# A change to a kernel

A Trainium2 kernel in Tile for eight cores. Each change is traced through the code before it is run; then its result is given, and at the end why.

## The inputs

From the reference program:

~~~python
kernel_name = 'mk_adaln_d1_jaxref_r8_ed7e6e'
~~~

The reference program's inputs, by name, type and shape, before any split over the cores:

~~~text
L0_attn_x: bfloat16 [16, 512, 128]
L0_attn_norm_g: bfloat16 [128]
L0_attn_norm_b: bfloat16 [128]
L0_attn_f_Win: bfloat16 [512, 128]
L0_attn_f_convw: bfloat16 [256, 1, 4]
L0_attn_f_convb: bfloat16 [256]
L0_attn_f_Wx: bfloat16 [40, 256]
L0_attn_f_Wdt: bfloat16 [256, 8]
L0_attn_f_bdt: bfloat16 [256]
L0_attn_f_Alog: bfloat16 [256, 16]
L0_attn_f_D: bfloat16 [256]
L0_attn_f_Wout: bfloat16 [128, 256]
L0_attn_b_Win: bfloat16 [512, 128]
L0_attn_b_convw: bfloat16 [256, 1, 4]
L0_attn_b_convb: bfloat16 [256]
L0_attn_b_Wx: bfloat16 [40, 256]
L0_attn_b_Wdt: bfloat16 [256, 8]
L0_attn_b_bdt: bfloat16 [256]
L0_attn_b_Alog: bfloat16 [256, 16]
L0_attn_b_D: bfloat16 [256]
L0_attn_b_Wout: bfloat16 [128, 256]
L0_ffn_gate_w: bfloat16 [128, 8]
L0_ffn_ew1: bfloat16 [8, 128, 256]
L0_ffn_ew2: bfloat16 [8, 128, 256]
L0_ffn_ew3: bfloat16 [8, 256, 128]
L0_ffn_sw1: bfloat16 [128, 256]
L0_ffn_sw2: bfloat16 [128, 256]
L0_ffn_sw3: bfloat16 [256, 128]
L0_c: bfloat16 [16, 128]
L0_wmod: bfloat16 [128, 768]
~~~

## The kernel

This version passes the check below.

~~~python
import concourse.bass as bass
import concourse.tile as tile
from concourse import mybir
F32 = mybir.dt.float32
BF = mybir.dt.bfloat16
ALU = mybir.AluOpType
ACT = mybir.ActivationFunctionType
ET = mybir.EngineType
PSUM = bass.MemoryType.PSUM
SH = ("core_a", "core_b", "hbm")
DIRS = ("f", "b")
LA = 22
NH = 3
ND = 6
def input_shard_spec():
    return {"L0_attn_x": (SH, None, None), "L0_c": (SH, None)}
def kernel(tc, ins, outs):
    with (
        tc.tile_pool(name="cst", bufs=1) as cst,
        tc.tile_pool(name="wk", bufs=2) as wk,
        tc.tile_pool(name="pb", bufs=3, space=PSUM) as pbp,
        tc.tile_pool(name="py", bufs=2, space=PSUM) as pyp,
        tc.tile_pool(name="pa", bufs=1, space=PSUM) as pap,
        tc.tile_pool(name="pm", bufs=2, space=PSUM) as pmp,
        tc.tile_pool(name="dr", bufs=1, space=bass.MemoryType.DRAM) as drp,
        tc.manual_schedule(engines={ET.Activation, ET.DVE, ET.Pool, ET.PE}),
    ):
        body(tc, ins, outs, cst, wk, pbp, pyp, pap, pmp, drp)
def body(tc, ins, outs, cst, wk, pbp, pyp, pap, pmp, drp):
    nc = tc.nc
    out = outs[0]
    nd = ins["L0_attn_x"]
    V, S, P, PE = nc.vector, nc.scalar, nc.gpsimd, nc.tensor
    def pm(dtype=F32, n=512):
        return pmp.tile([128, n], dtype, name="pm", tag="pm")
    def pb_(dtype=F32, n=512):
        return pbp.tile([128, n], dtype, name="pb", tag="pb")
    def pa_():
        return pap.tile([128, 512], F32, name="pa")
    xs = [cst.tile([128, 4, 128], BF, name=f"xs{b}") for b in range(2)]
    def load_x(eng, b):
        eng.dma_start(xs[b][:].rearrange("p (c j) d -> p c j d", c=2), nd[b].rearrange("(c p j) d -> p c j d", c=2, p=128))
    cT = cst.tile([128, 2], BF, name="cT")
    nc.sync.dma_start(cT[:], ins["L0_c"][:, :].rearrange("b k -> k b"))
    load_x(nc.sync, 0)
    wmod = cst.tile([128, 768], BF, name="wmod")
    S.dma_start(wmod[:], ins["L0_wmod"][:, :])
    W = {}
    def load_win(eng, z):
        p = f"L0_attn_{z}_"
        w = W[z] = {}
        w["Win"] = cst.tile([128, 4, 128], BF, name=f"Win{z}")
        eng.dma_start(w["Win"][:], ins[p + "Win"][:, :].rearrange("(c e) d -> e c d", e=128))
        sm = w["sm"] = cst.tile([128, 2, 23], BF, name=f"sm{z}")
        eng.dma_start(sm[:, :, 0:4], ins[p + "convw"][:, :, :].rearrange("(h p) o j -> p h (o j)", p=128))
    def load_w(eng, z, skip):
        if not skip:
            load_win(eng, z)
        p = f"L0_attn_{z}_"
        w = W[z]
        sm = w["sm"]
        eng.dma_start(sm[:, :, 4:5], ins[p + "convb"][:].rearrange("(h p o) -> p h o", p=128, o=1))
        w["Wx"] = cst.tile([40, 256], BF, name=f"Wx{z}")
        eng.dma_start(w["Wx"][:], ins[p + "Wx"][:, :])
        w["Wdt"] = cst.tile([128, 2, 8], BF, name=f"Wdt{z}")
        eng.dma_start(w["Wdt"][:], ins[p + "Wdt"][:, :].rearrange("(h p) r -> p h r", p=128))
        eng.dma_start(sm[:, :, 5:6], ins[p + "bdt"][:].rearrange("(h p o) -> p h o", p=128, o=1))
        eng.dma_start(sm[:, :, 6:7], ins[p + "D"][:].rearrange("(h p o) -> p h o", p=128, o=1))
        eng.dma_start(sm[:, :, 7:23], ins[p + "Alog"][:, :].rearrange("(h p) n -> p h n", p=128))
    ngb = cst.tile([128, 2], BF, name="ngb")
    load_w(nc.sync, "f", 0)
    P.dma_start(ngb[:, 0:1], ins["L0_attn_norm_g"][:].rearrange("(p o) -> p o", o=1))
    P.dma_start(ngb[:, 1:2], ins["L0_attn_norm_b"][:].rearrange("(p o) -> p o", o=1))
    load_x(nc.sync, 1)
    ones = cst.tile([128, 4], BF, name="ones")
    V.memset(ones[:], 1.0)
    one32 = cst.tile([128, 1], F32, name="one32")
    V.memset(one32[:], 1.0)
    idb = cst.tile([128, 128], BF, name="idb")
    idf = cst.tile([128, 128], F32, name="idf")
    def diag(o, i, n):
        P.affine_select(
            out=o, in_=i.unsqueeze(2).to_broadcast([128, n, 128]), pattern=[[0, n], [-1, 128]],
            base=0, channel_multiplier=1, compare_op=ALU.is_equal, fill=0.0)
    diag(idb[:].unsqueeze(1), ones[:, 0:1], 1)
    mhalf = cst.tile([128, 8], F32, name="mhalf")
    V.memset(mhalf[:], -0.5)
    ngf = cst.tile([128, 2], F32, name="ngf")
    xnT = [cst.tile([128, 518], BF, name=f"xnT{b}") for b in range(2)]
    for b in range(2):
        P.memset(xnT[b][:, 0:3], 0.0)
        P.memset(xnT[b][:, 515:518], 0.0)
    one_r = cst.tile([1, 128], BF, name="one_r")
    V.memset(one_r[:], 1.0)
    inc_r = cst.tile([1, 384], BF, name="inc_r")
    V.memset(inc_r[:], 0.0)
    V.memset(inc_r[:, 128:256], 1.0)
    sc = cst.tile([128, 2], F32, name="sc")
    S.activation(sc[:], mhalf[:, 0:2], ACT.Silu)
    S.activation(sc[:], cT[:], ACT.Silu)
    load_win(S, "b")
    load_w(nc.sync, "b", 1)
    s2 = cst.tile([128, 2, 2], BF, name="s2")
    scb = [cst.tile([128, 2, 128], BF, name=f"scb{b}") for b in range(2)]
    mod = cst.tile([128, 2, 768], F32, name="mod")
    def mod_s():
        V.tensor_copy(s2[:, 0], sc[:])
        V.tensor_tensor(out=s2[:, 1], in0=sc[:], in1=s2[:, 0], op=ALU.subtract)
        for b in range(2):
            V.tensor_copy(scb[b][:], s2[:, :, b].unsqueeze(2).to_broadcast([128, 2, 128]))
    def mod_mm(b, q, pool=pm):
        ps = pool()
        PE.matmul(ps[:, 0:384], lhsT=one_r[:], rhs=inc_r[:], start=True, stop=False)
        for i in range(2):
            PE.matmul(ps[:, 0:384], lhsT=scb[b][:, i, :], rhs=wmod[:, q * 384:(q + 1) * 384], start=False, stop=(i == 1))
        S.activation(mod[:, b, q * 384:(q + 1) * 384], ps[:, 0:384], ACT.Copy)
    def M(b, i):
        return mod[:, b, i * 128:(i + 1) * 128]
    def bc4(b, i):
        return M(b, i).unsqueeze(1).to_broadcast([128, 4, 128])
    def gates():
        g = mod[:].rearrange("p b (i d) -> p b i d", i=6)[:, :, 2::3, :]
        sg = wk.tile([128, 2, 2, 128], F32, name="sg", tag="xsT", bufs=2)
        ng = wk.tile([128, 2, 2, 128], F32, name="ng", tag="xsT", bufs=2)
        V.tensor_scalar(out=sg[:], in0=g, scalar1=0.0, scalar2=2.0, op0=ALU.is_ge, op1=ALU.mult)
        V.tensor_scalar(out=ng[:], in0=g, scalar1=-1.0, scalar2=0.25, op0=ALU.mult, op1=ALU.max)
        V.tensor_tensor(out=ng[:], in0=ng[:], in1=g, op=ALU.max)
        V.scalar_tensor_tensor(out=g, in0=sg[:], scalar=-1.0, in1=ng[:], op0=ALU.add, op1=ALU.mult)
    def stats(src, nj=4):
        st = wk.tile([128, 4, 6], F32, name="st")
        mv = wk.tile([128, 4, 2], F32, name="mv")
        rs = wk.tile([128, 4], F32, name="rs")
        for j in range(nj):
            V.bn_stats(out=st[:, j, :], in_=src[:, j, :])
        for j in range(nj):
            V.bn_aggr(out=mv[:, j, :], in_=st[:, j, :])
        V.tensor_scalar_add(rs[:, 0:nj], mv[:, 0:nj, 1], 1e-5)
        P.tensor_tensor(out=rs[:, 0:nj], in0=rs[:, 0:nj], in1=mhalf[:, 0:nj], op=ALU.pow)
        return mv, rs
    def apply(dst, src, b, isc, ish, mv, rs, nj=4):
        for j in range(nj):
            V.scalar_tensor_tensor(out=dst[:, j, :], in0=src[:, j, :], scalar=mv[:, j, 0:1], in1=M(b, isc), op0=ALU.subtract, op1=ALU.mult)
        for j in range(nj):
            V.scalar_tensor_tensor(out=dst[:, j, :], in0=dst[:, j, :], scalar=rs[:, j:j + 1], in1=M(b, ish), op0=ALU.mult, op1=ALU.add)
    xg = [cst.tile([128, 4, 128], F32, name=f"xg{b}") for b in range(2)]
    hs = {}
    sts = {}
    def norm1s(b):
        sts[b] = stats(xs[b])
    def norm1a(b):
        h = hs[b] = wk.tile([128, 4, 128], F32, name="h")
        apply(h, xs[b], b, 1, 0, *sts[b])
        sts[b] = stats(h)
    def norm2a(b):
        h = hs[b]
        xh = wk.tile([128, 4, 128], BF, name="xh", bufs=1)
        mv, rs = sts[b]
        for j in range(4):
            V.tensor_scalar(out=xh[:, j, :], in0=h[:, j, :], scalar1=mv[:, j, 0:1], scalar2=rs[:, j:j + 1], op0=ALU.subtract, op1=ALU.mult)
        sts[b, 0] = xh
    def norm2t(b):
        ps = sts[b, 1] = pm(BF)
        for j in range(4):
            PE.transpose(ps[:, j * 128:(j + 1) * 128], sts[b, 0][:, j, :], idb[:])
    def norm2b(b):
        S.activation(
            xnT[b][:, 3:515].rearrange("d (c p j) -> d c j p", c=2, j=2),
            sts[b, 1][:].rearrange("d (c j p) -> d c j p", c=2, j=2), ACT.Identity, scale=ngf[:, 0:1], bias=ngf[:, 1:2])
    def norm_x(b):
        P.tensor_tensor(out=xg[b][:], in0=hs[b][:], in1=bc4(b, 2), op=ALU.mult)
        P.tensor_tensor(out=xg[b][:], in0=xg[b][:], in1=xs[b][:], op=ALU.add)
    def prep_s(z):
        smf = W[z]["smf"] = cst.tile([128, 2, 23], F32, name=f"smf{z}")
        V.tensor_copy(smf[:, :, 0:5], W[z]["sm"][:, :, 0:5])
    def prep_s2(z):
        V.tensor_copy(W[z]["smf"][:, :, 5:23], W[z]["sm"][:, :, 5:23])
    def prep_d(z):
        w = W[z]
        for hf in range(2):
            dw = w["dw", hf] = wk.tile([128, 4, 128], BF, name="dw")
            diag(dw[:], w["smf"][:, hf, 0:4], 4)
    def prep_w(z):
        w = W[z]
        WT = w["WT"] = cst.tile([128, 2, 4, 128], BF, name=f"WT{z}")
        for hf in range(2):
            ps = pb_()
            for j in range(4):
                PE.matmul(ps[:, j * 128:(j + 1) * 128], lhsT=w["Win"][:, hf, :], rhs=w["dw", hf][:, j, :], start=True, stop=True)
            S.activation(WT[:, hf], ps[:].rearrange("p (j e) -> p j e", j=4), ACT.Copy)
    def prep_x(z):
        w = W[z]
        ps = pm(BF)
        for hf in range(2):
            PE.transpose(ps[:, hf * 40:(hf + 1) * 40], w["Wx"][:, hf * 128:(hf + 1) * 128], idb[0:40, 0:40])
        for hf in range(2):
            PE.transpose(ps[0:8, 128 + hf * 128:256 + hf * 128], w["Wdt"][:, hf, :], idb[:])
        WxT = w["WxT"] = cst.tile([128, 2, 40], BF, name=f"WxT{z}")
        WdT = w["WdT"] = cst.tile([8, 256], BF, name=f"WdT{z}")
        S.activation(WxT[:].rearrange("p h r -> p (h r)"), ps[:, 0:80], ACT.Copy)
        S.activation(WdT[:], ps[0:8, 128:384], ACT.Copy)
        ps = pm(BF)
        for hf in range(2):
            PE.transpose(ps[:, hf * 128:(hf + 1) * 128], w["Win"][:, 2 + hf, :], idb[:])
        WzT = w["WzT"] = cst.tile([128, 256], BF, name=f"WzT{z}")
        S.activation(WzT[:], ps[:, 0:256], ACT.Copy)
    def prep_D(z):
        dD = W[z]["dD"] = cst.tile([128, 2, 128], BF, name=f"dD{z}")
        diag(dD[:], W[z]["smf"][:, :, 6], 2)
    def prep_wout(z):
        w = W[z]
        Wout = cst.tile([128, 256], BF, name=f"Wout{z}")
        nc.sync.dma_start(Wout[:], ins[f"L0_attn_{z}_Wout"][:, :])
        ps = pm(BF)
        for hf in range(2):
            PE.transpose(ps[:, hf * 128:(hf + 1) * 128], Wout[:, hf * 128:(hf + 1) * 128], idb[:])
        WoT = cst.tile([128, 256], BF, name=f"WoT{z}")
        S.activation(WoT[:], ps[:, 0:256], ACT.Copy)
        w["WoG"] = [cst.tile([128, 2, 128], BF, name=f"WoG{z}{b}") for b in range(2)]
        for b in range(2):
            P.tensor_tensor(out=w["WoG"][b][:], in0=WoT[:].rearrange("p (h d) -> p h d", h=2),
                            in1=M(b, 2).unsqueeze(1).to_broadcast([128, 2, 128]), op=ALU.mult)
    u = [[cst.tile([128, 2, 512], BF, name=f"u{b}{zi}") for zi in range(2)] for b in range(2)]
    zs = [[cst.tile([128, 2, 512], BF, name=f"zs{b}{zi}") for zi in range(2)] for b in range(2)]
    def in_u(b, zi, hf, pool=pm):
        w = W[DIRS[zi]]
        ps = pool()
        for j in range(4):
            s = j if zi == 0 else 6 - j
            PE.matmul(ps[:], lhsT=w["WT"][:, hf, j, :], rhs=xnT[b][:, s:s + 512], start=(j == 0), stop=(j == 3))
        S.activation(u[b][zi][:, hf], ps[:], ACT.Silu, bias=w["smf"][:, hf, 4:5])
    def in_z(b, zi, hf, pool=pm):
        w = W[DIRS[zi]]
        ps = pool()
        PE.matmul(ps[:], lhsT=w["WzT"][:, hf * 128:(hf + 1) * 128], rhs=xnT[b][:, 3:515], start=True, stop=True)
        S.activation(zs[b][zi][:, hf], ps[:], ACT.Silu)
    dts = {}
    Bg = {}
    Cg = {}
    Cbt = {}
    xds = {}
    A = [cst.tile([128, 2, 16], F32, name=f"A{zi}") for zi in range(2)]
    cdr = drp.tile([2, 2, 16, 512], BF, name="cdr")
    def xproj(b, zi):
        w = W[DIRS[zi]]
        uu = u[b][zi]
        ps = pm()
        for hf in range(2):
            PE.matmul(ps[0:40, :], lhsT=w["WxT"][:, hf, :], rhs=uu[:, hf, :], start=(hf == 0), stop=(hf == 1))
        xds[b, zi, 1] = ps
        ps = xds[b, zi, 2] = pa_()
        for tt in range(4):
            for hf in range(2):
                PE.matmul(ps[:, tt * 32:(tt + 1) * 32], lhsT=uu[:, hf, tt * 128:(tt + 1) * 128],
                          rhs=w["WxT"][:, hf, 8:40], start=(hf == 0), stop=(hf == 1))
    def xproj_e(b, zi):
        xd = xds[b, zi] = wk.tile([40, 512], BF, name="xd")
        V.tensor_copy(xd[:], xds[b, zi, 1][0:40, :])
        nc.sync.dma_start(cdr[zi, b], xd[24:40, :])
        ps = xds[b, zi, 2]
        pv = ps[:, 0:128].rearrange("p (t n) -> p t n", t=4)
        bg = Bg[b, zi] = wk.tile([128, 4, 4, 4], BF, name="Bg")
        V.tensor_copy(bg[:].rearrange("p g t n -> p t g n"), pv[:, :, 0:16].rearrange("p t (g n) -> p t g n", g=4))
        cg = Cg[b, zi] = wk.tile([128, 4, 4], BF, name="Cg")
        V.tensor_copy(cg[:], pv[:, :, 16::4])
    def cpath(b, zi, g):
        return (b, zi) != (0, 0) or g >= 2
    def load_C(b, zi, g):
        Cb = Cbt[b, zi, g] = cst.tile([128, 4, 512], BF, name="Cb", tag="Cb", bufs=4)
        f = 1 if cpath(b, zi, g) else 0
        nc.sync.dma_start(Cb[:, f:4], cdr[zi, b, 4 * g + f:4 * g + 4].unsqueeze(0).to_broadcast([128, 4 - f, 512]))
    def dtproj(b, zi, hf):
        w = W[DIRS[zi]]
        if hf == 0:
            dts[b, zi] = cst.tile([128, 2, 512], F32, name="dt", tag="dt", bufs=3)
        ps = pm()
        PE.matmul(ps[:], lhsT=w["WdT"][:, hf * 128:(hf + 1) * 128], rhs=xds[b, zi][0:8, :], start=True, stop=True)
        S.activation(dts[b, zi][:, hf], ps[:], ACT.Softplus, bias=w["smf"][:, hf, 5:6])
    dgt = {}
    duT = {}
    pys = {}
    a_t = {}
    b_t = {}
    hh_t = {}
    units = [(b, zi, hf, 0, 512) for b in range(2) for zi in range(2) for hf in range(2)]
    units[-1:] = [(1, 1, 1, 256, 512), (1, 1, 1, 0, 256)]
    NK = 16 * len(units)
    T = []
    for k in range(NK):
        T.append(0.0 if k == 0 else T[-1] + (units[(k - 1) // 16][4] - units[(k - 1) // 16][3]) / 512)
    kp = [[cst.tile([128, 16], F32, name=f"kp{b}{hf}") for hf in range(2)] for b in range(2)]
    zdr = drp.tile([5, 128, 128, 16], BF, name="zdr")
    def zero_diag():
        zt = cst.tile([128, 128, 16], BF, name="dgt", tag="dgt", bufs=ND)
        V.memset(zt[:], 0.0)
        for g in (4, 0, 1, 2, 3):
            nc.sync.dma_start(zdr[g], zt[:])
    def diag_bc(b, zi, g):
        t = cst.tile([128, 128, 16], BF, name="dgt", tag="dgt", bufs=ND)
        src = (Bg[b, zi][:, g] if g < 4 else Cg[b, zi][:]).rearrange("p t n -> p (t n)")
        if (b, zi) == (0, 0) and g < 4:
            tv = t[:].rearrange("p e r -> p (e r)").rearrange("p (r e) -> p r e", r=16)
            diag(tv, src, 16)
            dgt[b, zi, g] = lambda tt, q, tv=tv: tv[:, tt * 4 + q, :]
        else:
            dgt[b, zi, g] = lambda tt, q, t=t: t[:, :, tt * 4 + q]
            base = zdr[g]
            dd = bass.AP(tensor=base.tensor, offset=base.offset, ap=[[129 * 16, 128], [1, 16]])
            nc.sync.dma_start(dd, src)
            nc.sync.dma_start(t[:], zdr[g])
    def prep_unit(b, zi, hf):
        du = duT[b, zi, hf, 0] = wk.tile([128, 512], BF, name="du", bufs=1)
        (V if (b, zi, hf) == (0, 0, 0) else P).tensor_tensor(out=du[:], in0=dts[b, zi][:, hf], in1=u[b][zi][:, hf], op=ALU.mult)
    def prep_unit_t(b, zi, hf, eng=None):
        du = duT[b, zi, hf, 0]
        ps = pm(BF)
        for tt in range(4):
            PE.transpose(ps[:, tt * 128:(tt + 1) * 128], du[:, tt * 128:(tt + 1) * 128], idb[:])
        t = duT[b, zi, hf] = wk.tile([128, 512], BF, name="duT")
        if eng is V:
            V.tensor_copy(t[:], ps[:])
        else:
            S.activation(t[:], ps[:], ACT.Copy)
    def loc(k):
        ui, n = divmod(k, 16)
        b, zi, hf, lo, hi = units[ui]
        return ui, n, b, zi, hf, lo, hi, n // 4, n % 4
    def emit_a(k):
        ui, n, b, zi, hf, lo, hi, g, q = loc(k)
        if k >= NK - 16:
            return
        t = cst.tile([128, 512], BF, name="a", tag="a", bufs=LA + 2)
        a_t[k] = t[:, lo:hi]
        if lo:
            a_t[k + 16] = t[:, 0:lo]
        S.activation(t[:], dts[b, zi][:, hf], ACT.Exp, scale=A[zi][:, hf, n:n + 1])
    def pb_mm(k):
        ui, n, b, zi, hf, lo, hi, g, q = loc(k)
        w = hi - lo
        if w == 512 or n % 2 == 0:
            b_t["t"] = pb_()
        off = 0 if w == 512 else n % 2 * 256
        pb = b_t[k] = b_t["t"][:, off:off + w]
        for tt in range(lo // 128, hi // 128):
            PE.matmul(pb[:, tt * 128 - lo:(tt + 1) * 128 - lo], lhsT=duT[b, zi, hf][:, tt * 128:(tt + 1) * 128], rhs=dgt[b, zi, g](tt, q), start=True, stop=True)
    def scan(k):
        ui, n, b, zi, hf, lo, hi, g, q = loc(k)
        w = hi - lo
        if q == 0:
            hh_t[ui, g, 0] = wk.tile([128, 512], BF, name="hq")
            dst = hh_t[ui, g, 0][:, :w]
        else:
            if q == 1:
                hh_t[ui, g] = wk.tile([128, 3, 512], BF, name="hh", bufs=NH)
            dst = hh_t[ui, g][:, q - 1, :w]
        a, pb = a_t[k], b_t[k]
        if zi == 0:
            V.tensor_tensor_scan(out=dst, data0=a, data1=pb, initial=0.0, op0=ALU.mult, op1=ALU.add)
        else:
            ini = 0.0 if hi == 512 else kp[b][hf][:, n:n + 1]
            V.tensor_tensor_scan(out=dst[:, ::-1], data0=a[:, ::-1], data1=pb[:, ::-1], initial=ini, op0=ALU.mult, op1=ALU.add)
    def carry(k):
        ui, n, b, zi, hf, lo, hi, g, q = loc(k)
        if lo == 256:
            if q == 0:
                P.tensor_copy(kp[b][hf][:, n:n + 1], hh_t[ui, g, 0][:, 0:1])
            elif q == 3:
                P.tensor_copy(kp[b][hf][:, n - 2:n + 1], hh_t[ui, g][:, :, 0])
    def c_trans(k):
        ui, n, b, zi, hf, lo, hi, g, q = loc(k)
        w = hi - lo
        if n == 0:
            pys[ui] = pyp.tile([128, 512], F32, name="py")
            PE.matmul(pys[ui][:, :w], lhsT=W[DIRS[zi]]["dD"][:, hf, :], rhs=u[b][zi][:, hf, lo:hi], start=True, stop=False, skip_group_check=True)
        hqT = hh_t[ui, g, 1] = wk.tile([128, 512], BF, name="hqT")
        if not cpath(b, zi, g):
            P.tensor_tensor(out=hqT[:, :w], in0=hh_t[ui, g, 0][:, :w], in1=Cbt[b, zi, g][:, 0, lo:hi], op=ALU.mult)
            return
        ps = pm(BF)
        for tt in range(w // 128):
            PE.transpose(ps[:, tt * 128:(tt + 1) * 128], hh_t[ui, g, 0][:, tt * 128:(tt + 1) * 128], idb[:])
        S.activation(hqT[:, :w], ps[:, :w], ACT.Copy)
    def c_mm(k):
        ui, n, b, zi, hf, lo, hi, g, q = loc(k)
        w = hi - lo
        hqT = hh_t[ui, g, 1]
        if not cpath(b, zi, g):
            PE.matmul(pys[ui][:, :w], lhsT=idb[:], rhs=hqT[:, :w], start=False, stop=False, skip_group_check=True)
            return
        for tt in range(w // 128):
            PE.matmul(pys[ui][:, tt * 128:(tt + 1) * 128], lhsT=hqT[:, tt * 128:(tt + 1) * 128], rhs=dgt[b, zi, 4](lo // 128 + tt, g), start=False, stop=False, skip_group_check=True)
    def h_c(k):
        ui, n, b, zi, hf, lo, hi, g, q = loc(k)
        w = hi - lo
        if q == 3 and k < NK - 1:
            hh_t[ui, g, 2] = wk.tile([128, 3, 512], BF, name="hc")
        if k == NK - 2:
            hh_t[ui, g, 2] = wk.tile([128, 3, 512], BF, name="hc")
            i0, i1, eng = 0, 2, V
        elif k == NK - 1:
            i0, i1, eng = 2, 3, V
        elif q == 3:
            i0, i1, eng = 0, 3, P
        else:
            return
        eng.tensor_tensor(out=hh_t[ui, g, 2][:, i0:i1, :w], in0=hh_t[ui, g][:, i0:i1, :w], in1=Cbt[b, zi, g][:, 1 + i0:1 + i1, lo:hi], op=ALU.mult)
    def n_sum(k, ii=range(3)):
        ui, n, b, zi, hf, lo, hi, g, q = loc(k)
        w = hi - lo
        for i in ii:
            PE.matmul(pys[ui][:, :w], lhsT=idb[:], rhs=hh_t[ui, g, 2][:, i, :w], start=False, stop=(g == 3 and i == 2), skip_group_check=True)
    def fin_unit(ui):
        b, zi, hf, lo, hi = units[ui]
        V.tensor_tensor(out=zs[b][zi][:, hf, lo:hi], in0=zs[b][zi][:, hf, lo:hi], in1=pys[ui][:, :hi - lo], op=ALU.mult)
    acc_bf = [cst.tile([128, 4, 128], BF, name=f"acc{b}") for b in range(2)]
    gw = cst.tile([128, 8], BF, name="gw")
    w1 = cst.tile([128, 9, 256], BF, name="w1")
    w2 = cst.tile([128, 9, 256], BF, name="w2")
    w3 = cst.tile([128, 9, 2, 128], BF, name="w3")
    EX = (8, 0, 1, 2, 3, 4, 5, 6, 7)
    def load_moe():
        e = nc.sync
        e.dma_start(gw[:], ins["L0_ffn_gate_w"][:, :])
        e.dma_start(w1[:, 8, :], ins["L0_ffn_sw1"][:, :])
        e.dma_start(w2[:, 8, :], ins["L0_ffn_sw2"][:, :])
        e.dma_start(w3[:, 8, :, :], ins["L0_ffn_sw3"][:, :].rearrange("(k h) d -> h k d", h=128))
        e.dma_start(w1[:, 0:8, :], ins["L0_ffn_ew1"][:, :, :].rearrange("e d h -> d e h"))
        e.dma_start(w2[:, 0:8, :], ins["L0_ffn_ew2"][:, :, :].rearrange("e d h -> d e h"))
        for kk in range(2):
            e.dma_start(w3[:, 0:8, kk, :], ins["L0_ffn_ew3"][:, kk * 128:(kk + 1) * 128, :].rearrange("e h d -> h e d"))
    sl_n = [0]
    def sl_ring():
        i = sl_n[0] % 7
        sl_n[0] += 1
        return u[0][i // 2][:, i % 2] if i < 4 else wk.tile([128, 512], BF, name="sl", bufs=3)[:]
    class Post:
        def __init__(self, b, c):
            self.b, self.c = b, c
            self.sl, self.x2 = {}, {}
        def bc(self, i, n=2):
            return M(self.b, i).unsqueeze(1).to_broadcast([128, n, 128])
        def outproj(self):
            b, c = self.b, self.c
            ps = self.ps = pm()
            for j in range(2):
                for zi, z in enumerate(DIRS):
                    for hf in range(2):
                        PE.matmul(ps[:, j * 128:(j + 1) * 128], lhsT=zs[b][zi][:, hf, c * 256 + j:(c + 1) * 256:2], rhs=W[z]["WoG"][b][:, hf, :],
                                  start=(zi == 0 and hf == 0), stop=(zi == 1 and hf == 1))
        def add_x1(self):
            x1 = self.x1 = xg[self.b][:, 2 * self.c:2 * self.c + 2]
            V.tensor_tensor(out=x1, in0=x1, in1=self.ps[:, 0:256].rearrange("p (j d) -> p j d", j=2), op=ALU.add)
            self.st = stats(x1, 2)
        def norm(self):
            h2 = self.h2 = wk.tile([128, 2, 128], F32, name="h2", tag="h")
            apply(h2, self.x1, self.b, 4, 3, *self.st, nj=2)
            self.h2b = wk.tile([128, 2, 128], BF, name="h2b")
            P.tensor_copy(self.h2b[:], h2[:])
        def trans(self, pool=None):
            ps = self.ps = (pool or pm)()
            for j in range(2):
                PE.transpose(ps[:, j * 128:(j + 1) * 128], self.h2[:, j, :], idf[:])
        def evac(self):
            self.hT = wk.tile([128, 256], BF, name="hT")
            S.activation(self.hT[:], self.ps[:, 0:256], ACT.Copy)
        def low(self):
            self.lT = wk.tile([128, 256], BF, name="lT", bufs=1)
            V.tensor_tensor(out=self.lT[:], in0=self.ps[:, 0:256], in1=self.hT[:], op=ALU.subtract)
        def logits(self):
            ps = self.ps2 = pm()
            for j in range(2):
                PE.matmul(ps[:, j * 8:(j + 1) * 8], lhsT=self.hT[:, j * 128:(j + 1) * 128], rhs=gw[:], start=True, stop=False)
                PE.matmul(ps[:, j * 8:(j + 1) * 8], lhsT=self.lT[:, j * 128:(j + 1) * 128], rhs=gw[:], start=False, stop=True)
        def gate_a(self):
            lg = self.lg = wk.tile([128, 2, 8], F32, name="lg", bufs=1)
            V.tensor_copy(lg[:].rearrange("p j e -> p (j e)"), self.ps2[:, 0:16])
            mx = self.mx = wk.tile([128, 2, 8], F32, name="mx", bufs=1)
            for j in range(2):
                V.max(out=mx[:, j, :], in_=lg[:, j, :])
            th = self.th = wk.tile([128, 2], F32, name="th", bufs=1)
            V.tensor_tensor(out=th[:], in0=mx[:, :, 0], in1=mx[:, :, 1], op=ALU.subtract)
            S.activation(th[:], th[:], ACT.Tanh, scale=0.5)
        def gate_b(self):
            lg, mx, th = self.lg, self.mx, self.th
            wg = self.wg = wk.tile([128, 2, 8], F32, name="wg")
            p2 = wk.tile([128, 2], F32, name="p2", bufs=1)
            m1 = wk.tile([128, 2, 8], F32, name="m1", bufs=1)
            m2 = wk.tile([128, 2, 8], F32, name="m2", bufs=1)
            b8 = lambda t: t.unsqueeze(2).to_broadcast([128, 2, 8])
            V.tensor_tensor(out=m1[:], in0=lg[:], in1=b8(mx[:, :, 0]), op=ALU.is_ge)
            V.tensor_tensor(out=m2[:], in0=lg[:], in1=b8(mx[:, :, 1]), op=ALU.is_ge)
            V.tensor_scalar(out=p2[:], in0=th[:], scalar1=-0.5, scalar2=0.5, op0=ALU.mult, op1=ALU.add)
            V.tensor_tensor(out=m1[:], in0=m1[:], in1=b8(th[:]), op=ALU.mult)
            V.tensor_tensor(out=m2[:], in0=m2[:], in1=b8(p2[:]), op=ALU.mult)
            V.tensor_tensor(out=wg[:], in0=m1[:], in1=m2[:], op=ALU.add)
            self.dg = {}
            self.xsT = wk.tile([128, 8, 256], BF, name="xsT", bufs=2)
        def route_d(self, j):
            dg = self.dg[j] = wk.tile([128, 8, 128], BF, name="dgw")
            diag(dg[:], self.wg[:, j, :], 8)
        def route(self, j, e4, pool, eng):
            ps = pool()
            for e in range(4):
                PE.matmul(ps[:, e * 128:(e + 1) * 128], lhsT=self.h2b[:, j, :], rhs=self.dg[j][:, e4 * 4 + e, :], start=True, stop=True)
            o, i = self.xsT[:, e4 * 4:e4 * 4 + 4, j * 128:(j + 1) * 128], ps[:].rearrange("p (e t) -> p e t", e=4)
            if eng is V:
                V.tensor_copy(o, i)
            else:
                S.activation(o, i, ACT.Copy)
        def ex_1(self, e, pool, dst=None):
            ps = pool()
            for hf in range(2):
                PE.matmul(ps[:, hf * 256:(hf + 1) * 256], lhsT=w1[:, e, hf * 128:(hf + 1) * 128], rhs=self.hT[:], start=True, stop=True)
            self.sl[e] = sl_ring() if dst is None else dst
            S.activation(self.sl[e], ps[:], ACT.Silu)
        def ex_2(self, e, pool, evac):
            ps = pool()
            for hf in range(2):
                PE.matmul(ps[:, hf * 256:(hf + 1) * 256], lhsT=w2[:, e, hf * 128:(hf + 1) * 128],
                          rhs=self.hT[:] if e == 8 else self.xsT[:, e], start=True, stop=True)
            self.x2[e] = ps[:]
            if evac:
                self.x2[e] = wk.tile([128, 512], BF, name="x2", bufs=4)[:]
                S.activation(self.x2[e], ps[:], ACT.Copy)
        def ex_p(self, e, eng=V):
            eng.tensor_tensor(out=self.sl[e], in0=self.sl[e], in1=self.x2[e], op=ALU.mult)
        def ex_3(self, e, pool=None):
            if e == 8:
                self.acc = (pool or pa_)()
            for j in range(2):
                for hf in range(2):
                    PE.matmul(self.acc[:, j * 128:(j + 1) * 128], lhsT=self.sl[e][:, hf * 256 + j * 128:hf * 256 + (j + 1) * 128], rhs=w3[:, e, hf, :],
                              start=(e == 8 and j == 0 and hf == 0), stop=(e == 7 and hf == 1), skip_group_check=True)
        def finish(self):
            for j in range(2):
                o1 = wk.tile([128, 128], F32, name="o1")
                V.tensor_tensor(out=o1[:], in0=M(self.b, 5), in1=self.acc[:, j * 128:(j + 1) * 128], op=ALU.mult)
                V.tensor_tensor(out=acc_bf[self.b][:, 2 * self.c + j], in0=o1[:], in1=self.x1[:, j], op=ALU.add)
        def gather(self):
            b, c = self.b, self.c
            every = cst.tile([128, 8, 256], BF, name="dgt", tag="dgt", bufs=ND)
            with tc.collective(replica_groups=[list(range(8))], shared_outs=[every[:]], sems=1) as cc:
                (recv,) = cc.sems
                cc.remote_dma_broadcast_einops(every[:], acc_bf[b][:, 2 * c:2 * c + 2].rearrange("p j d -> p (j d)"), remote_sem=recv, repeat="R p f -> S p R f")
                cc.wait_inc(recv, 16, acquire=[every[:]])
            nc.sync.dma_start(
                out=out[:, :, :].rearrange("(r b) (c p j) d -> b c p r (j d)", b=2, c=2, p=128)[b, c], in_=every[:])
    def busy(n):
        ps = pap.tile([128, 512], F32, name="pa")
        for _ in range(n):
            PE.matmul(ps[:], lhsT=idb[:], rhs=W["f"]["Win"][:].rearrange("p c e -> p (c e)"), start=True, stop=True)
    mod_s()
    norm1s(0)
    mod_mm(0, 0, pb_)
    mod_mm(1, 0, pb_)
    prep_s("f")
    prep_d("f")
    prep_x("f")
    norm1a(0)
    prep_w("f")
    busy(5)
    V.tensor_copy(ngf[:], ngb[:])
    prep_s2("f")
    S.activation(A[0][:], W["f"]["smf"][:, :, 7:23], ACT.Exp)
    S.activation(sc[:], sc[:], ACT.Silu)
    norm2a(0)
    norm2t(0)
    busy(2)
    norm2b(0)
    in_u(0, 0, 0, pb_)
    in_u(0, 0, 1, pb_)
    V.tensor_scalar(out=A[0][:], in0=A[0][:], scalar1=-1.0, scalar2=None, op0=ALU.mult)
    prep_s("b")
    prep_s2("b")
    norm1s(1)
    prep_D("f")
    norm1a(1)
    xproj(0, 0)
    xproj_e(0, 0)
    for g in range(4):
        load_C(0, 0, g)
    diag_bc(0, 0, 0)
    dtproj(0, 0, 0)
    dtproj(0, 0, 1)
    prep_unit(0, 0, 0)
    norm2a(1)
    prep_unit_t(0, 0, 0, V)
    diag_bc(0, 0, 1)
    diag_bc(0, 0, 2)
    prep_d("b")
    prep_D("b")
    side = {}
    hold = []
    def kat(k, f, *a):
        side.setdefault(min(k, NK + 11), []).append(lambda: f(*a))
    def at(t, f, *a):
        k = next((i for i in range(NK) if T[i] >= t - 1e-6), NK + int(2 * (t - 128)))
        kat(k, f, *a)
    def hat(t, f, *a):
        at(t, f, *a)
        hold.append((t, t + 0.99))
    def A_b():
        S.activation(A[1][:], W["b"]["smf"][:, :, 7:23], ACT.Exp)
    def A_bn():
        V.tensor_scalar(out=A[1][:], in0=A[1][:], scalar1=-1.0, scalar2=None, op0=ALU.mult)
    at(0, zero_diag)
    at(0, norm2t, 1)
    at(1, norm2b, 1)
    at(1, diag_bc, 0, 0, 4)
    at(2, load_moe)
    at(3, prep_w, "b")
    at(3, diag_bc, 0, 0, 3)
    at(5, prep_x, "b")
    at(21, mod_mm, 0, 1)
    at(22, mod_mm, 1, 1)
    at(8, A_b)
    at(10, A_bn)
    hat(9, in_u, 0, 1, 0)
    hat(9, in_z, 0, 0, 0)
    hat(10, in_u, 0, 1, 1, pa_)
    hat(11, in_z, 0, 0, 1)
    at(12, xproj, 0, 1)
    at(13, xproj_e, 0, 1)
    at(14, dtproj, 0, 1, 0)
    at(14, dtproj, 0, 1, 1)
    hold.append((9, 14.99))
    at(27, gates)
    at(30, prep_wout, "f")
    at(31, norm_x, 0)
    at(32, prep_wout, "b")
    at(80, norm_x, 1)
    at(40, lambda: diag(idf[:].unsqueeze(1), one32[:, 0:1], 1))
    hold.append((33, 45.99))
    def table_silu():
        S.activation(sc[:], mhalf[:, 0:2], ACT.Silu)
    for t in (33, 90, 112):
        at(t, table_silu)
    for i, (b, zi, hf) in enumerate([(1, 0, 0), (1, 0, 1), (1, 1, 0), (1, 1, 1)]):
        at(34 + i, in_u, b, zi, hf)
    for i, (b, zi, hf) in enumerate([(0, 1, 0), (0, 1, 1), (1, 0, 0), (1, 0, 1), (1, 1, 0), (1, 1, 1)]):
        at(38 + i // 2, in_z, b, zi, hf, pm if i % 2 else pa_)
    at(38, xproj, 1, 0)
    at(40, xproj_e, 1, 0)
    at(41, xproj, 1, 1)
    at(42, dtproj, 1, 0, 0)
    at(42, dtproj, 1, 0, 1)
    at(43, xproj_e, 1, 1)
    at(45, dtproj, 1, 1, 0)
    at(45, dtproj, 1, 1, 1)
    for t, (b, zi, hf) in ((10, (0, 0, 1)), (26, (0, 1, 0)), (42, (0, 1, 1)), (58, (1, 0, 0)), (74, (1, 0, 1)), (90, (1, 1, 0)), (106, (1, 1, 1))):
        at(t, prep_unit, b, zi, hf)
        at(t + 2, prep_unit_t, b, zi, hf)
    for (b, zi), ts in (((0, 1), (20, 24, 28, 32)), ((1, 0), (52, 56, 60, 64)), ((1, 1), (84, 88, 92, 96))):
        for g in range(4):
            at(ts[g], load_C, b, zi, g)
            at(ts[g], diag_bc, b, zi, g)
            if g == 0 and cpath(b, zi, 0):
                at(ts[0] + 1, diag_bc, b, zi, 4)
    def post(b, c, t, d, te, de, fin=True):
        p = Post(b, c)
        for dt_, f in ((0, p.outproj), (1, p.add_x1), (3.5, p.norm), (5, p.trans), (5.5, p.evac), (7.5, p.low), (8, p.logits), (9.5, p.gate_a), (12, p.gate_b)):
            at(t + d * dt_, f)
        for j in range(2):
            at(t + d * (12.5 + j), p.route_d, j)
            for e4 in range(2):
                at(t + d * (15 + 1.5 * j + e4), p.route, j, e4, pm, S)
        for i, e in enumerate(EX):
            at(te + de * i, p.ex_1, e, pm)
            at(te + de * i, p.ex_2, e, pm, True)
            at(te + de * i + 3, p.ex_p, e, V if i % 3 else P)
            at(te + de * i + 6, p.ex_3, e)
        hold.append((te - 1, te + 9 * de))
        if fin:
            at(te + de * 8 + 7, p.finish)
            at(te + de * 8 + 8, p.gather)
        return p
    def py_():
        return pyp.tile([128, 512], F32, name="py")
    def sl_tile():
        return cst.tile([128, 512], BF, name="a", tag="a", bufs=LA + 2)[:]
    X, Y = Post(1, 0), Post(1, 1)
    for dt_, f in ((124, Y.outproj), (124.5, Y.add_x1), (125.5, Y.norm), (126.5, Y.trans), (126.5, Y.evac), (127, Y.low), (127, Y.logits), (127.5, Y.gate_a)):
        at(dt_, f)
    post(0, 1, 73, 1, 91, 1.15)
    p00 = post(0, 0, 77, 1, 113, 1.05, False)
    ka = 0
    def emit(lim):
        nonlocal ka
        if ka < min(NK, lim + 1):
            emit_a(ka)
            ka += 1
    for _ in range(3):
        emit(99)
    pb_mm(0)
    pb_mm(1)
    kb = 2
    def K(t):
        return next((i for i in range(NK) if T[i] >= t - 1e-6), NK + int(2 * (t - 128)))
    nsum_at, cmm_at = {}, {}
    for k in range(0, NK, 4):
        b, zi, hf, lo, hi = units[k // 16]
        cmm_at.setdefault(k + (4 if cpath(b, zi, k % 16 // 4) else 7), []).append(k)
    for ui, (b, zi, hf, lo, hi) in enumerate(units):
        full = hi - lo == 512
        for k in range(16 * ui + 3, 16 * ui + 16, 4):
            nsum_at.setdefault(K(T[k] + (6 if full else 2.5)), []).append(k)
        if ui < len(units) - 1:
            kat(K(T[16 * ui + 15] + (8 if full else 4)), fin_unit, ui)
    for k in range(NK + 12):
        if k < NK and not any(h <= T[k] < h2 for h, h2 in hold):
            for _ in range(2 if k < 26 or k > 98 and k % 4 else 1 + k % 2):
                emit(k + LA)
        if ka <= k < NK:
            emit(NK)
        while kb < NK and T[kb] <= (T[k] if k < NK else T[-1] + 1) + 2:
            pb_mm(kb)
            kb += 1
        if k < NK:
            scan(k)
            carry(k)
            h_c(k)
        if k >= 1 and (k - 1) % 4 == 0 and k - 1 < NK:
            c_trans(k - 1)
        for kc in cmm_at.get(k, ()):
            c_mm(kc)
        for kk in nsum_at.get(k, ()):
            if kk < NK - 8:
                n_sum(kk)
        for f in side.get(k, ()):
            f()
        if k == NK:
            n_sum(NK - 5)
            n_sum(NK - 1, (0, 1))
            Y.ex_1(8, pb_, sl_tile())
            Y.ex_1(0, pb_, sl_tile())
            n_sum(NK - 1, (2,))
            break
    for k in range(NK + 1, NK + 12):
        for f in side.get(k, ()):
            f()
    seq = [(Y, e) for e in range(8)] + [(X, e) for e in EX]
    first = [(Y, e) for e in range(3, 8)] + [(X, e) for e in EX]
    slow = (6, 9, 12)
    todo = {}
    for i, (p, e) in enumerate(seq):
        todo.setdefault(i + (4 if i in slow else 2), []).append((p, e))
    def step(i):
        if i < len(seq):
            p, e = seq[i]
            p.ex_2(e, py_ if i in slow else pm, i in slow)
            if i in slow:
                p.ex_p(e, P)
        if first:
            p, e = first.pop(0)
            p.ex_1(e, pb_, sl_tile())
        if 1 <= i <= len(seq) and i - 1 not in slow:
            p, e = seq[i - 1]
            p.ex_p(e)
        for p, e in todo.get(i, ()):
            p.ex_3(e, py_ if p is X else None)
        if i in (11, len(seq) + 1):
            p = Y if i == 11 else X
            p.finish()
            p.gather()
    Y.gate_b()
    Y.route_d(0)
    Y.route_d(1)
    fin_unit(len(units) - 1)
    X.outproj()
    Y.ex_1(1, pb_, sl_tile())
    Y.ex_2(8, py_, False)
    Y.ex_1(2, pb_, sl_tile())
    Y.route(0, 0, py_, S)
    Y.route(0, 1, pb_, S)
    X.add_x1()
    Y.ex_p(8)
    p00.finish()
    p00.gather()
    Y.route(1, 0, py_, S)
    Y.route(1, 1, pb_, V)
    Y.ex_3(8)
    X.norm()
    step(0)
    X.trans(py_)
    X.evac()
    step(1)
    X.low()
    X.logits()
    step(2)
    X.gate_a()
    step(3)
    X.gate_b()
    X.route_d(0)
    X.route_d(1)
    for i in range(4, len(seq) + 2):
        step(i)
        if i in (4, 6):
            j = i // 2 - 2
            X.route(j, 0, pb_, S)
            X.route(j, 1, pb_, S)
~~~

## The check

Each version is built for the chip and then run in the instruction-level simulator with its race detector on. The run must end, and the outputs must be finite and agree with the reference within bounds. A version can fail by a data race, a semaphore race, a deadlock, NaN or inf, wrong values, a read of memory that it has not written, or a refusal by the build. The simulator fills memory that was never written with NaN and refuses most reads of bytes that still belong to an earlier tile. Tile gives a tile its slot at its first write; tiles of one tag take their slots in the order in which the code first writes them, while other ready work may be reordered; a deadlock over slots is found when the kernel is built.

## Change 1, to the kernel above

~~~diff
--- before.py
+++ after.py
@@ -432,6 +432,8 @@
         i = sl_n[0] % 7
         sl_n[0] += 1
         return u[0][i // 2][:, i % 2] if i < 4 else wk.tile([128, 512], BF, name="sl", bufs=3)[:]
+    def warm(ps):
+        PE.matmul(ps[:], lhsT=idb[:], rhs=w2[:, 0:2, :].rearrange("p e h -> p (e h)"), start=True, stop=True)
     class Post:
         def __init__(self, b, c):
             self.b, self.c = b, c
@@ -457,6 +459,8 @@
             P.tensor_copy(self.h2b[:], h2[:])
         def trans(self, pool=None):
             ps = self.ps = (pool or pm)()
+            if pool:
+                warm(ps)
             for j in range(2):
                 PE.transpose(ps[:, j * 128:(j + 1) * 128], self.h2[:, j, :], idf[:])
         def evac(self):
@@ -512,8 +516,10 @@
                 PE.matmul(ps[:, hf * 256:(hf + 1) * 256], lhsT=w1[:, e, hf * 128:(hf + 1) * 128], rhs=self.hT[:], start=True, stop=True)
             self.sl[e] = sl_ring() if dst is None else dst
             S.activation(self.sl[e], ps[:], ACT.Silu)
-        def ex_2(self, e, pool, evac):
+        def ex_2(self, e, pool, evac, warmup=False):
             ps = pool()
+            if warmup:
+                warm(ps)
             for hf in range(2):
                 PE.matmul(ps[:, hf * 256:(hf + 1) * 256], lhsT=w2[:, e, hf * 128:(hf + 1) * 128],
                           rhs=self.hT[:] if e == 8 else self.xsT[:, e], start=True, stop=True)
@@ -730,8 +736,6 @@
         if k == NK:
             n_sum(NK - 5)
             n_sum(NK - 1, (0, 1))
-            Y.ex_1(8, pb_, sl_tile())
-            Y.ex_1(0, pb_, sl_tile())
             n_sum(NK - 1, (2,))
             break
     for k in range(NK + 1, NK + 12):
@@ -739,14 +743,14 @@
             f()
     seq = [(Y, e) for e in range(8)] + [(X, e) for e in EX]
     first = [(Y, e) for e in range(3, 8)] + [(X, e) for e in EX]
-    slow = (6, 9, 12)
+    slow = (3, 6, 9, 12)
     todo = {}
     for i, (p, e) in enumerate(seq):
         todo.setdefault(i + (4 if i in slow else 2), []).append((p, e))
     def step(i):
         if i < len(seq):
             p, e = seq[i]
-            p.ex_2(e, py_ if i in slow else pm, i in slow)
+            p.ex_2(e, py_ if i in slow else pm, i in slow, i < 6)
             if i in slow:
                 p.ex_p(e, P)
         if first:
@@ -761,39 +765,41 @@
             p = Y if i == 11 else X
             p.finish()
             p.gather()
+    Y.ex_1(8, pb_, sl_tile())
+    fin_unit(len(units) - 1)
+    X.outproj()
     Y.gate_b()
     Y.route_d(0)
     Y.route_d(1)
-    fin_unit(len(units) - 1)
-    X.outproj()
+    Y.ex_1(0, pb_, sl_tile())
+    Y.ex_2(8, py_, False)
+    X.add_x1()
     Y.ex_1(1, pb_, sl_tile())
-    Y.ex_2(8, py_, False)
     Y.ex_1(2, pb_, sl_tile())
-    Y.route(0, 0, py_, S)
-    Y.route(0, 1, pb_, S)
-    X.add_x1()
-    Y.ex_p(8)
     p00.finish()
     p00.gather()
+    Y.route(0, 0, py_, S)
+    Y.route(0, 1, pm, S)
     Y.route(1, 0, py_, S)
-    Y.route(1, 1, pb_, V)
+    Y.route(1, 1, pm, S)
+    X.norm()
+    Y.ex_p(8)
     Y.ex_3(8)
-    X.norm()
     step(0)
     X.trans(py_)
     X.evac()
     step(1)
     X.low()
     X.logits()
+    X.gate_a()
     step(2)
-    X.gate_a()
-    step(3)
     X.gate_b()
     X.route_d(0)
     X.route_d(1)
+    step(3)
     for i in range(4, len(seq) + 2):
         step(i)
-        if i in (4, 6):
-            j = i // 2 - 2
+        if i in (4, 5):
+            j = i - 4
             X.route(j, 0, pb_, S)
             X.route(j, 1, pb_, S)
~~~

### Trace

1. The hunks in order.
 - New `warm(ps)`: one matmul of `idb` by `w2[:, 0:2, :]` into a whole PSUM tile.
 - `trans`: calls `warm` when a pool is given (only `X.trans(py_)`).
 - `ex_2`: new argument `warmup`, warming its own tile.
 - Loop exit: `Y.ex_1(8)` and `Y.ex_1(0)` removed from between the `n_sum` calls.
 - `slow` gains 3: Y's expert 3 uses `py_`, an `x2` copy and Pool.
 - `step`: `i < 6` warms.
 - Tail reordered: `fin_unit`, `X.outproj` and `X.add_x1` earlier; `Y.route(·,1)` moves from `pb_` to `pm`, and the last evacuation from V to S; `Y.ex_p(8)` after the routes; `X.gate_a` before `step(2)`; `step(3)` after `X.route_d`; X routes after steps 4 and 5.

2. Legality of `warm`. `idb` is [128,128] bf16. `w2[:, 0:2, :]` with `p e h -> p (e h)` is 512 contiguous bf16 columns. The output is [128,512] F32, 2048 bytes, exactly one bank, which the Trainium skill's PSUM page allows for one matmul. Every caller passes an F32 tile: `pm` default, `py_`. `w2` is filled by `load_moe` at `at(2, ...)`, and Tile orders the read behind those DMAs. The name `warm` is bound in `body` before `Post` calls it.

3. Does the warm result leak into a sum? In `ex_2` two matmuls follow, on columns 0:256 and 256:512, each `start=True, stop=True`. By the PSUM page a first matmul clears the bits and overwrites, so all 512 columns are replaced. PE writes land in issue order on that page, so the warm write cannot land late. In `X.trans`, two fp32 transposes replace columns 0:256, and `evac` and `low` read only `self.ps[:, 0:256]`. Columns 256:512 keep garbage that nobody reads. The group opened by `warm` is closed at once, so no open accumulation is disturbed.

4. PSUM `py` order (2 slots) in the tail. `fin_unit(7)` is placed at T = 119.5+4 = 123.5, k=135, so `pys[7]` is dead by k=144; call that slot A. `pys[8]` holds B until `fin_unit(8)`, now the second tail call. `Y.ex_2(8, py_)` takes A, `Y.route(0,0)` takes B. `Y.route(1,0, py_)` needs A (freed by `Y.ex_p(8)`, later in the text) or B (freed by the S copy of `route(0,0)`). Can waiting for A close a cycle? `Y.ex_p(8)` is on V behind `Y.gate_b`, `X.add_x1`, `p00.finish`, `X.norm`. These need `X.outproj` and p00's `ex_3`, earlier on PE; the Pool `pow` of `stats`, which sits behind `Y.route_d`; and the Silu of `ex_1(8)`, early on S. None needs a PE instruction at or after `route(1,0)`. PE waits and V proceeds, so there is no cycle with either slot.

5. `X.trans(py_)` then gets a slot after `ex_p(8)` or the S copy of `route(1,0)`, both already issued. `step(3)`'s `ex_2(3, py_)` follows `X.evac` and `X.low`. Steps 6 and 9 are released by their S copies. `X.ex_3(8, py_)` runs at `todo[10]` and keeps one slot to the end; step 12 uses the other. Two suffice.

6. `pm` order (2 slots). `X.outproj` takes one, freed by `X.add_x1`. `Y.route(0,1)` and `Y.route(1,1)` are freed by S copies. Then `ex_2(0)`, `ex_2(1)`, `X.logits`, `ex_2(2)`. `X.logits` needs `ex_p(0)`, issued on V in step 1. `ex_2(2)` needs either `ex_p(1)` on V in step 2 or `X.gate_a`, now before it. V runs `low`, `gate_a`, `ex_p(1)`; `gate_a` needs only the logits matmul. No loop forms.

7. `pb` (3 slots): every tail user is an `ex_1` or an X route, all evacuated on S in the same order as PE writes. `pa`: `Y.ex_3(8)` waits for `p00.finish`, which precedes it on V. Closed.

8. Accumulation with `slow = (3, 6, 9, 12)`. `todo`: Y's 0 at 2, 1 at 3, 2 at 4, 4 at 6, 3 and 5 at 7, 7 at 9, 6 at 10; finish at 11. X: 8 at 10, 0 at 13, 3 at 16, 7 at 18; finish at 18, after the `todo` loop in that step. All eighteen products are included once. `start` occurs only at expert 8, first in each. Expert 6 adds after the `stop` of expert 7; on the PSUM page `last_mm` behaves as 0x0, so it still accumulates. For i=3, `ex_p(3, P)` multiplies the SBUF copy, since `evac` is true, so Pool never touches PSUM. V skips it at i=4 because `i - 1 not in slow`. Its `sl` came from `ex_1(3)` in step 0.

9. SBUF tags. `sl_tile` is called 4+14 = 18 times against LA+2 = 24 slots, first writes on S in order 8, 0, 1, 2, then `first`; the old `a` tiles are fully scanned by then. `x2` has 4 slots for four slow experts. `dgw` has 2: `X.route_d` waits for Y's four routes, all earlier on PE. `lg`, `mx`, `th`, `m1`, `m2`, `p2` have one slot: `Y.gate_b` precedes `X.gate_a` on V. `h`, `h2b`, `hT`, `xsT` for X take p00's slots, already finished with. `lT`: Y's is read by `Y.logits` at k=142.

10. Values before use. `X.outproj` needs `zs` columns 0:256, written by `fin_unit(8)` just before. `ex_2(0)` of Y needs routes (0,0) and (1,0); 4 to 7 need (0,1) and (1,1): all issued before step 0. X's routes finish after step 5, while X's first `xsT` read is step 9. `X.ex_1(8)` at step 5 needs `X.hT`, written after step 0. `idf` was made at 40.

11. Gathers keep the order (0,1), (0,0), Y, X, and `every` keeps its tag and semaphore use. p00's gather still comes after `X.add_x1`'s `pow` and before `X.norm`'s Pool copy.

12. The riskiest new access is `Y.route(1,0, py_)` ahead of `Y.ex_p(8)`; it closes because V reaches `ex_p(8)` without any later PE work. The warm writes in `ex_2` are overwritten by the `start=True` matmuls over the same columns, and what the warm write in `X.trans` leaves in columns 256:512 nobody reads. No fault is found, so the forecast is that the version passes.

Verdict before the run: it passes the check (chance of passing: 90 in 100).

### Result

The version passed the check.

## Why change 1 passed

A near version deadlocked:

~~~text
concourse.bass_interp.DeadlockException: Deadlock detected!
Tile pa_3031 (needed by I-3032, InstMatmult from kernel.py::537) is waiting for a slot of tag 'pa' (without tag= or offset=, a tile's tag is its name) of pool 'pa' (bufs=1); all of that tag's slots are held by pa_2704.
If the tiles on a line above must be live at the same time, raise bufs= for their tag or give some of them another tag.
Core 0, ins I-3033, InstMatmult from kernel.py::537 deadlocked waiting for instruction I-3032, InstMatmult from kernel.py::537 to start in instruction I-3033
[cut]
~~~

From that version to this one:

~~~diff
--- before.py
+++ after.py
@@ -777,5 +777,6 @@
     Y.ex_1(1, pb_, sl_tile())
     Y.ex_1(2, pb_, sl_tile())
-    Y.ex_p(8)
+    p00.finish()
+    p00.gather()
     Y.route(0, 0, py_, S)
     Y.route(0, 1, pm, S)
@@ -783,4 +784,5 @@
     Y.route(1, 1, pm, S)
     X.norm()
+    Y.ex_p(8)
     Y.ex_3(8)
     step(0)
@@ -796,6 +798,4 @@
     X.route_d(1)
     step(3)
-    p00.finish()
-    p00.gather()
     for i in range(4, len(seq) + 2):
         step(i)
~~~

The tightest place is the `pa` pool, opened with `bufs=1`. `p00` keeps its accumulator there until `finish` reads `self.acc`. `Y.ex_3(8)` then asks for a new tile through `(pool or pa_)()`. In the passing version `p00.finish()` stands before `Y.ex_3(8)`. Its V work needs only `p00`'s matmuls, all issued before the tail, and earlier V work that waits on no PE instruction from `Y.ex_3(8)` onward. So the slot is freed.

In the near version `p00.finish()` and `p00.gather()` stood after `step(3)`. V had to pass `X.low` and its `ex_p` calls of `step(1)` to `step(3)` first. These read results of `X.trans` and `ex_2`, queued on PE behind `Y.ex_3(8)`, which waited for the slot that `finish` would free. The message says tag `pa` (`bufs=1`) was held by `pa_2704` and wanted by `pa_3031` for I-3032, an InstMatmult. The message does not name the calls, but by the hunk headers line 537 is the matmul of `ex_3`, and the last two `ex_3` accumulators taken from `pa` are those of `p00` and Y.

The deciding rule comes from the code and the message: with one slot, and where `manual_schedule` fixes PE's order, the last read of the old tile must not wait for work queued behind the first matmul into the new one.

The trace in hindsight. Step 7 decided it, in one line. Its words "which precedes it on V" are false: `Y.ex_3(8)` is matmuls on PE. What holds is that `p00.finish` precedes it in the text and waits for no PE work from `Y.ex_3(8)` onward. Step 7 did not list the V work ahead of `p00.finish`; step 4 had listed most of it, since the same V calls stand before `Y.ex_p(8)`. The recounts in steps 4, 5, 8 and 9 agree: k=135, 18 `sl_tile` calls, `X.ex_3(8)` at `todo[10]`, last product at 18. The pass settles, for the build and the simulator, the `py` and `pm` slot questions of steps 4 to 6. Chip behaviour was not run.

To carry over. When reordering a tail under `manual_schedule` around a PSUM tag with one slot, check that neither the old tile's last reader nor anything queued ahead of that reader needs work at or behind the new tile's first matmul.
